# Source counting split into two halves with key staging moved later, and mask matmuls issued ahead in the layer-1 attention pipeline

A Trainium2 kernel in raw Bass, reviewed for correctness before it was run.

## The reference

~~~python
import numpy as np
import jax
import jax.numpy as jnp
def _softmax(x, axis=-1):
    return jax.nn.softmax(x, axis=axis)
def _gelu(x):
    return jax.nn.gelu(x, approximate=True)
def _silu(x):
    return jax.nn.silu(x)
def _sigmoid(x):
    return jax.nn.sigmoid(x)
def _layernorm(x, axis=-1, eps=1e-05):
    m = jnp.mean(x, axis=axis, keepdims=True)
    v = jnp.var(x, axis=axis, keepdims=True)
    return (x - m) / jnp.sqrt(v + eps)
def _scatter_add(tgt, idx, src, axis=0):
    return tgt.at[idx].add(src)
def _segment_sum(src, seg, n):
    return jax.ops.segment_sum(src, seg, n)
kernel_name = 'mk_gnn_preln_d2_gnn_r8_329982'
def setup_inputs(seed: int=0):
    np.random.seed(seed)
    _w = jnp.asarray
    def _rec_inputs():
        import jax
        import jax.numpy as jnp
        _gk = jax.random.key(seed)
        x = -0.000202 + 1 * jax.random.normal(jax.random.fold_in(_gk, 1), (6250, 128), jnp.float32)
        _s = jax.random.randint(jax.random.fold_in(_gk, 2), (100000,), 0, 6250, jnp.int32)
        _d = jax.random.randint(jax.random.fold_in(_gk, 3), (100000,), 0, 6250, jnp.int32)
        _loop = jnp.arange(6250, dtype=jnp.int32)
        src = jnp.concatenate([_s, _d, _loop])
        dst = jnp.concatenate([_d, _s, _loop])
        _o = jnp.argsort(dst, stable=True)
        src = src[_o]
        dst = dst[_o]
        edge_attr_128 = 2.93046e-05 + 1.00006 * jax.random.normal(jax.random.fold_in(_gk, 11), (206250, 128), jnp.float32)
        edge_attr_128_n2 = 2.93046e-05 + 1.00006 * jax.random.normal(jax.random.fold_in(_gk, 12), (206250, 128), jnp.float32)
        return (x, src, dst, edge_attr_128, edge_attr_128_n2)
    x, src, dst, edge_attr_128, edge_attr_128_n2 = _rec_inputs()
    def _L0_gnn_setup():
        import jax, jax.numpy as jnp
        import numpy as np
        N = 6250
        E = 100000
        D = 128
        LN_EPS = 1e-05
        key = jax.random.key(seed)
        ks = jax.random.split(key, 6)
        x = jax.random.normal(ks[0], (N, D), dtype=jnp.float32)
        edge_index = jax.random.randint(ks[1], (2, E), 0, N, dtype=jnp.int64)
        W_lin = jax.random.normal(ks[2], (D, D), dtype=jnp.float32) / np.sqrt(D).astype(np.float32)
        W_gcn = jax.random.normal(ks[3], (D, D), dtype=jnp.float32) / np.sqrt(D).astype(np.float32)
        b_gcn = jnp.zeros((D,), dtype=jnp.float32)
        gamma = jnp.ones((D,), dtype=jnp.float32)
        beta = jnp.zeros((D,), dtype=jnp.float32)
        return {'x': x, 'edge_index': edge_index, 'W_lin': W_lin, 'W_gcn': W_gcn, 'b_gcn': b_gcn, 'gamma': gamma, 'beta': beta}
    _L0_gnn_all = _L0_gnn_setup()
    _L0_gnn_in = {k: v for k, v in _L0_gnn_all.items() if k in ('W_lin', 'W_gcn', 'b_gcn', 'gamma', 'beta')}
    del _L0_gnn_all
    def _L1_gnn_setup():
        import jax, jax.numpy as jnp
        import numpy as np
        N, E, DIM, HEADS = (1250, 80000, 128, 4)
        key = jax.random.key(seed)
        ks = jax.random.split(key, 13)
        s = 1.0 / np.sqrt(DIM)
        inp = {'q_nodes': jax.random.normal(ks[0], (N, DIM), jnp.float32), 'k_edges': jax.random.normal(ks[1], (E, DIM), jnp.float32), 'v_edges': jax.random.normal(ks[2], (E, DIM), jnp.float32), 'Wq': jax.random.normal(ks[3], (DIM, DIM), jnp.float32) * s, 'bq': jax.random.normal(ks[4], (DIM,), jnp.float32) * s, 'Wk': jax.random.normal(ks[5], (DIM, DIM), jnp.float32) * s, 'bk': jax.random.normal(ks[6], (DIM,), jnp.float32) * s, 'Wv': jax.random.normal(ks[7], (DIM, DIM), jnp.float32) * s, 'bv': jax.random.normal(ks[8], (DIM,), jnp.float32) * s, 'Wo': jax.random.normal(ks[9], (DIM, DIM), jnp.float32) * s, 'bo': jax.random.normal(ks[10], (DIM,), jnp.float32) * s, 'edge_index': jax.random.randint(ks[11], (2, E), 0, N, jnp.int64)}
        return inp
    _L1_gnn_all = _L1_gnn_setup()
    _L1_gnn_in = {k: v for k, v in _L1_gnn_all.items() if k in ('Wq', 'bq', 'Wk', 'bk', 'Wv', 'bv', 'Wo', 'bo')}
    del _L1_gnn_all
    return {'x': x, 'src': src, 'dst': dst, 'edge_attr_128': edge_attr_128, 'edge_attr_128_n2': edge_attr_128_n2, 'L0_gnn_W_lin': _L0_gnn_in['W_lin'], 'L0_gnn_W_gcn': _L0_gnn_in['W_gcn'], 'L0_gnn_b_gcn': _L0_gnn_in['b_gcn'], 'L0_gnn_gamma': _L0_gnn_in['gamma'], 'L0_gnn_beta': _L0_gnn_in['beta'], 'L1_gnn_Wq': _L1_gnn_in['Wq'], 'L1_gnn_bq': _L1_gnn_in['bq'], 'L1_gnn_Wk': _L1_gnn_in['Wk'], 'L1_gnn_bk': _L1_gnn_in['bk'], 'L1_gnn_Wv': _L1_gnn_in['Wv'], 'L1_gnn_bv': _L1_gnn_in['bv'], 'L1_gnn_Wo': _L1_gnn_in['Wo'], 'L1_gnn_bo': _L1_gnn_in['bo']}
def reference(x, src, dst, edge_attr_128, edge_attr_128_n2, L0_gnn_W_lin, L0_gnn_W_gcn, L0_gnn_b_gcn, L0_gnn_gamma, L0_gnn_beta, L1_gnn_Wq, L1_gnn_bq, L1_gnn_Wk, L1_gnn_bk, L1_gnn_Wv, L1_gnn_bv, L1_gnn_Wo, L1_gnn_bo):
    import jax
    import jax.numpy as jnp
    def _L0_gnn_ref(x, edge_index, W_lin, W_gcn, b_gcn, gamma, beta):
        import jax, jax.numpy as jnp
        import numpy as np
        N = 6250
        E = 100000
        D = 128
        LN_EPS = 1e-05
        n = x.shape[0]
        h = x @ W_lin.T if False else x @ W_lin
        h = h @ W_gcn
        loops = jnp.arange(n, dtype=edge_index.dtype)
        src = jnp.concatenate([edge_index[0], loops])
        dst = jnp.concatenate([edge_index[1], loops])
        deg = jax.ops.segment_sum(jnp.ones_like(dst, dtype=h.dtype), dst, num_segments=n)
        dinv = jnp.where(deg > 0, jax.lax.rsqrt(jnp.maximum(deg, 1e-12)), 0.0)
        norm = dinv[src] * dinv[dst]
        msg = h[src] * norm[:, None]
        out = jax.ops.segment_sum(msg, dst, num_segments=n) + b_gcn
        mu = jnp.mean(out, axis=-1, keepdims=True)
        var = jnp.mean(jnp.square(out - mu), axis=-1, keepdims=True)
        y = (out - mu) * jax.lax.rsqrt(var + LN_EPS) * gamma + beta
        return jax.nn.relu(y)
    def _L1_gnn_ref(q_nodes, k_edges, v_edges, Wq, bq, Wk, bk, Wv, bv, Wo, bo, edge_index):
        import jax, jax.numpy as jnp
        import numpy as np
        N, E, DIM, HEADS = (1250, 80000, 128, 4)
        n, dim = q_nodes.shape
        e = k_edges.shape[0]
        heads = HEADS
        d_head = dim // heads
        scale = d_head ** (-0.5)
        dst = edge_index[0]
        q = (q_nodes @ Wq + bq).reshape(n, heads, d_head)
        k = (k_edges @ Wk + bk).reshape(e, heads, d_head)
        v = (v_edges @ Wv + bv).reshape(e, heads, d_head)
        score = jnp.einsum('ehd,ehd->eh', q[dst], k) * scale
        seg_max = jax.ops.segment_max(score, dst, num_segments=n)
        ex = jnp.exp(score - seg_max[dst])
        denom = jax.ops.segment_sum(ex, dst, num_segments=n)
        attn = ex / denom[dst]
        weighted = (v * attn[..., None]).reshape(e, dim)
        agg = jax.ops.segment_sum(weighted, dst, num_segments=n)
        return agg @ Wo + bo
    edge_index = jnp.stack([src, dst])
    h = jnp.maximum(_layernorm(x, axis=-1), 0.0)
    x = x + _L0_gnn_ref(h, edge_index, L0_gnn_W_lin, L0_gnn_W_gcn, L0_gnn_b_gcn, L0_gnn_gamma, L0_gnn_beta)
    h = jnp.maximum(_layernorm(x, axis=-1), 0.0)
    x = x + _L1_gnn_ref(h, edge_attr_128, edge_attr_128_n2, L1_gnn_Wq, L1_gnn_bq, L1_gnn_Wk, L1_gnn_bk, L1_gnn_Wv, L1_gnn_bv, L1_gnn_Wo, L1_gnn_bo, edge_index)
    return x
_drawn_inputs = setup_inputs
def setup_inputs(seed=0):
    import zlib
    import numpy as np
    out = dict(_drawn_inputs(seed))
    spreads = {'L0_gnn_b_gcn': (0.0, 0.1), 'L0_gnn_gamma': (1.0, 0.2), 'L0_gnn_beta': (0.0, 0.1)}
    factors = {'L1_gnn_bq': 3.803, 'L1_gnn_bk': 8.0}
    for name, (base, spread) in spreads.items():
        noise = np.random.default_rng([zlib.crc32(name.encode()), seed]).standard_normal(out[name].shape)
        drawn = base * np.exp(spread * noise) if base else spread * noise
        out[name] = jnp.asarray(drawn.astype(out[name].dtype))
    for name, factor in factors.items():
        out[name] = (out[name] * factor).astype(out[name].dtype)
    return out
~~~

## The kernel before

This version passed the check below.

Parts that the change does not touch are left out, as marked.

~~~python
from contextlib import ExitStack
import concourse.bass as bass
from concourse import mybir
F32 = mybir.dt.float32
I32 = mybir.dt.int32
BF16 = mybir.dt.bfloat16
F16 = mybir.dt.float16
ALU = mybir.AluOpType
ACT = mybir.ActivationFunctionType
AX_X = mybir.AxisListType.X
P = 128
D = 128
N = 6250
E = 206250
HEADS = 4
DH = D // HEADS
SCALE = float(DH) ** -0.5
EPS = 1e-5
TILES = -(-N // P)
NT = TILES + TILES % 2
SN = P // HEADS
PARTS = P // SN
STILES = -(-N // SN)
W = E // P
TAIL = E - W * P
USED = W + 1
COLS = 1616
SC = 8
GC = 4
GE = GC * P
RING = 4
SGC = 3
SGE = SGC * P
VW = D + 1
def groups(edges, tiles, slots, ring):
    n = -(-(edges + tiles * (slots - 1)) // slots)
    return n + -n % ring
NGD = groups(E, TILES, GE, RING)
PAD_KEY = P * P - 1
BIG = 2.0 ** 100
FLOOR = -1.0e29
JUNK = (COLS - W) * P
NEXT_OUT_OF_ORDER = 63
P_BITS = P.bit_length() - 1
LOADS_W = 13
HC = 16
HOT_STEPS = COLS // HC
ROW = 272
ONE_AT = 2 * D
KEY_AT = 2 * D + 1
STREAMS = 8
KRING = 3
STEPS = -(-USED // STREAMS)
SHORT = STREAMS - (USED - (STEPS - 1) * STREAMS)
LANES = STILES * STREAMS
RANK_BANKS = 4
LANES_BANK = LANES // RANK_BANKS
HIS, LOS = 14, 16
LO_BITS = LOS.bit_length() - 1
SN_BITS = SN.bit_length() - 1
GN = 2
GW = TILES * GN
KW = 64
KW_BITS = KW.bit_length() - 1
KW_NODES = 16
PAD_K = float(KW * KW_NODES - 1)
GROUPS_T = P // GN
QUADS = HC // 4
QUADS_T = GROUPS_T // 4
HOTS_T = GROUPS_T // HC
HOTS = TILES * HOTS_T
HOTS_K = P // HC
KEY_BATCHES = NT * GROUPS_T // P
HG = 6
HM, HN = HG * HIS, HG * LOS
HALF_TILES = STILES // 2
FIRST_STEPS = 136
PART_EDGES = (FIRST_STEPS * STREAMS * P, E - FIRST_STEPS * STREAMS * P)
PART_BASE = (2, 1)
PART_PADS = tuple(n * SGE for n in PART_BASE)
PART_ROWS = (0, PART_EDGES[0] + PART_PADS[0])
PART_ENDS = (PART_EDGES[0], E + PART_PADS[0])
PART_EXTRA = tuple(e // SGE + e // SGE % 2 for e in PART_EDGES)
PART_USUAL = (5, 3)
USUAL = sum(PART_USUAL)
REST = sum(PART_EXTRA) - USUAL
UNITS = 2 * STILES + USUAL
XRING = 4
SLOTS = 12
GSLOTS = 4
COLUMNS = 4
OTHERS = 2
TURNS = 3
POOL_STEPS = (110, 136)
SENT_BY = ((0, 0), (56, 38), (STEPS, 114))
LATE = POOL_STEPS[1] + KRING
KEY_RING = 3
AMONG = 3
BATCH_T, GSTS = 10, 4
ROWS_EVERY = 23 / 8
AHEAD = {"l1_summed": 2}
FUSED = 1
# ... lines 103 to 105 left out
X_OVERWRITTEN = -(-3 * COLS // D)
SHIFT_STEPS = -(-(NT * PARTS + 4 * HEADS) // STREAMS)
# ... lines 108 to 110 left out
assert HIS * LOS >= STILES and HIS % 2 == 0 and HM <= P and HALF_TILES * 2 == STILES and all(n % 2 == 0 and n <= 1024 for n in PART_EXTRA) and REST % XRING == 0
def stream(s):
    return s * (STEPS - 1) + max(s - SHORT, 0), STEPS - (s < SHORT)
def need(eng, sem, count):
# ... lines 115 to 159 left out
def load(nc, m, sp):
# ... lines 161 to 170 left out
    for n in ("b_gcn", "gamma", "beta", "bo"):
        sp.dma_start(m["w"][n][:, :], m["arg"][n].rearrange("(a d) -> a d", a=1).to_broadcast([P, D])).then_inc(m["w_loaded"], 16)
    load_x(m, sp)
    for end, pads in zip(PART_ENDS, PART_PADS):
# ... lines 175 to 184 left out
def constants(nc, m, pool):
    c = Chain(pool, m["pool_chain"])
    pool.memset(m["raw"]["src"][:, :], PAD_KEY).then_inc(m["paddings"], 1)
    for t in ("iota_l", "ruler"):
        last = pool.iota(m[t][:, :], [[1, m[t].shape[1]]], base=0, channel_multiplier=0, allow_small_or_imprecise_dtypes=True)
# ... lines 190 to 226 left out
    pool.affine_select(out=m["whole_eights"][:, :], in_=m["whole_eights"][:, :], compare_op=ALU.is_ge, fill=0.0, base=N // 8 - 1,
                       pattern=[[-1, P // 8]], channel_multiplier=-(P // 8))
    for first, n, wide in ((0, GROUPS_T, GN), (GROUPS_T, P // 8, 8)):
        part = m["members"][:, first:first + n]
        c(pool.affine_select(out=part, in_=part, compare_op=ALU.is_ge, fill=0.0, base=0, pattern=[[-wide, n]], channel_multiplier=1))
        c(pool.affine_select(out=part, in_=part, compare_op=ALU.is_ge, fill=0.0, base=wide - 1, pattern=[[wide, n]], channel_multiplier=-1))
    c(pool.affine_select(out=m["out_b"][:, :], in_=m["out_b"][:, :], compare_op=ALU.not_equal, fill=-BIG, base=0,
                         pattern=[[-1, P]], channel_multiplier=1))
    c(pool.affine_select(out=m["headmask"][:, :], in_=m["headmask"][:, :], compare_op=ALU.is_ge, fill=0.0, base=0,
# ... lines 236 to 243 left out
def tile_groups(dve, c, totals, gc, base, ng, ngi, first, end):
    c(dve.tensor_scalar(ng, totals, float(gc * P - 1), None, ALU.add))
    c(dve.tensor_copy(ngi, ng))
    c(dve.tensor_scalar(ngi, ngi, P.bit_length() - 1, None, ALU.arith_shift_right))
    c(dve.tensor_copy(ng, ngi))
    c(dve.tensor_scalar(ng, ng, float(-(-2 ** 13 // gc)), None, ALU.mult))
    c(dve.tensor_copy(ngi, ng))
    c(dve.tensor_scalar(ngi, ngi, 13, None, ALU.arith_shift_right))
# ... lines 252 to 254 left out
    c(dve.memset(first, 0.0))
    c(dve.tensor_tensor_scan(end, ng, first, 0.0, ALU.add, ALU.add))
    c(dve.tensor_tensor(first, end, ng, ALU.subtract))
def source_counts(nc, m, dve, c):
    whole, tiles = m["whole"], m["tiles"]
    c(dve.tensor_scalar(whole, m["raw"]["src"][:, :], SN_BITS + LO_BITS, None, ALU.arith_shift_right))
    for w in range(2):
        last = dve.tensor_copy(m["his"][:, :, w], whole)
    c(last)
    c(dve.tensor_scalar(whole, m["raw"]["src"][:, :], SN_BITS, None, ALU.arith_shift_right))
    c(dve.tensor_copy(tiles, whole))
    c(dve.tensor_scalar(whole, whole, LOS - 1, None, ALU.bitwise_and))
    for w in range(2):
        last = dve.tensor_copy(m["los"][:, :, w], whole)
    c(last)
    c(dve.memset(m["keys_t"][:, STEPS - 1, :, :], float(PAD_KEY)))
    for first, end in ((0, SHORT), (SHORT, STREAMS)):
        at, n = stream(first)
        for w in range(2):
            dve.tensor_copy(m["keys_t"][:, 0:n, first:end, w], tiles[:, at:at + (end - first) * n].rearrange("p (s i) -> p i s", i=n))
        dve.tensor_copy(m["sources"][:, 0:n, first:end], m["raw"]["src"][:, at:at + (end - first) * n].rearrange("p (s i) -> p i s", i=n))
    for q in range(STREAMS):
        first, n = stream(q)
        k = q % 2
        need(dve, m["src_hot_read"], q - 1)
        for hot_n, key, wide in (("hot_hi", "his", HIS), ("hot_lo", "los", LOS)):
            last = dve.tensor_tensor(m[hot_n][k][:, 0:n, :].rearrange("p c (l w) -> p c l w", w=2),
                                     m["iota_l"][:, 0:wide].rearrange("p (a l w) -> p a l w", a=1, w=2).to_broadcast([P, n, wide // 2, 2]),
                                     in_pairs(m[key][:, first:first + n, :], wide), ALU.is_equal)
        last.then_inc(m["src_hot"], 1)
    dve.wait_ge(m["consts"], 2)
    c(dve.tensor_reduce(m["delta"][:, :], m["ident"][0:HM, 0:HM].rearrange("p (c h) -> p h c", h=HIS), AX_X, ALU.add))
    half = STREAMS // 2
    for part in range(2):
        for h in range(2):
            dve.wait_ge(m["src_hot_read"], half * (h + 1))
            c(dve.tensor_tensor(m["own"][:, part * 2 + h, :, :, :].rearrange("p s c l -> p (s c) l"),
                                m["bank"][part * 2 + h][0:HM, 0:half * HN].rearrange("p (x l) -> p x l", l=LOS),
                                column(m["same"][0:HM, :, :].rearrange("p s c -> p (s c)"), [HM, half * HG, LOS]), ALU.mult))
    c(dve.tensor_reduce(m["own_lo"][:, :, :], m["own"][:, :, :, :, :].rearrange("p h s c l -> p (h s) l c"), AX_X, ALU.add))
    shape = [HM, 2 * STREAMS, HIS, LOS]
    dve.tensor_tensor(m["spread"][:, :, :, :], m["own_lo"][:, :, :].rearrange("p s (a l) -> p s a l", a=1).to_broadcast(shape),
                      m["delta"][:, :].rearrange("p (a h b) -> p a h b", a=1, b=1).to_broadcast(shape), ALU.mult).then_inc(m["spread_ready"], 1)
    tile_hots(m, dve, 0)
    dve.wait_ge(m["src_counted"], 1)
    part_base(m, dve, c, 0).then_inc(m["row_base_ready"], 1)
def tile_hots(m, dve, i):
    dve.tensor_tensor(m["among"][i % AMONG].rearrange("p (s t w) -> p s t w", s=STREAMS, w=2),
                      m["ruler"][:, :].rearrange("p (a t w) -> p a t w", a=1, w=2).to_broadcast([P, STREAMS, STILES // 2, 2]),
                      in_pairs(m["keys_t"][:, i, :, :], STILES), ALU.is_equal).then_inc(m["hot_ready"], 1)
def part_base(m, dve, c, part):
    n, base = STILES, (m["row_base"], m["second_base"])[part]
    total, start, end = (m[t][:, part, :] for t in ("cnt_s", "start_s", "end_s"))
    c(dve.memset(base[:, 0, :], 0.0))
    for q in range(STREAMS):
        at = q % 2 * HIS * LOS
        c(dve.tensor_tensor(base[:, q + 1, :] if q < STREAMS - 1 else total, base[:, q, :],
                            m["bank"][part * STREAMS // 2 + q // 2][:, at:at + n], ALU.add))
    c(dve.memset(end, 0.0))
    c(dve.tensor_tensor_scan(start, total, end, 0.0, ALU.add, ALU.add))
    c(dve.tensor_tensor(start, start, total, ALU.subtract))
    if part:
        c(dve.tensor_scalar(start, start, float(PART_ROWS[1]), None, ALU.add))
    return dve.tensor_tensor(base[:, :, :], base[:, :, :], row_of(start, [P, STREAMS, n]), ALU.add)
def second_rows(m, dve, c):
    c(part_base(m, dve, c, 1))
    for b in range(RANK_BANKS):
        one = slice(P // RANK_BANKS * b, P // RANK_BANKS * b + 1)
        last = dve.tensor_copy(m["second_row"][one, :], m["second_base"][one, :, :].rearrange("p s t -> p (s t)")[:, b * LANES_BANK:(b + 1) * LANES_BANK])
    last.then_inc(m["row_base_ready"], 1)
    dve.wait_ge(m["row_base_ready"], 2)
def count_sources(nc, m, pe):
    half = STREAMS // 2
    for q in range(STREAMS):
        _, n = stream(q)
        k, at = q % 2, q % half * HN
        pe.wait_ge(m["src_hot"], q + 1)
        for part, (begin, end) in enumerate(((0, FIRST_STEPS), (FIRST_STEPS, n))):
            for g in range(begin, end, HG):
                j = min(HG, end - g)
                last = pe.matmul(m["bank"][part * 2 + q // half][0:j * HIS, at:at + j * LOS], m["hot_hi"][k][:, g:g + j, :].rearrange("p c h -> p (c h)"),
                                 m["hot_lo"][k][:, g:g + j, :].rearrange("p c l -> p (c l)"), start=(q % half == 0 and g == begin), stop=True, skip_group_check=True)
        last.then_inc(m["src_hot_read"], 1)
def spread_sums(nc, m, pe):
    pe.wait_ge(m["spread_ready"], 1)
    for q in range(0, 2 * STREAMS, 2):
        last = pe.matmul(m["bank"][q // 2][:, 0:2 * HIS * LOS], m["ones"][0:HM, :], m["spread"][:, q:q + 2, :, :].rearrange("p s h l -> p (s h l)"),
                         start=True, stop=True)
    last.then_inc(m["src_counted"], 1)
    pe.wait_ge(m["row_base_ready"], 1)
def prepare_weights(nc, m, pe):
    pe.wait_ge(m["w_loaded"], 16 * LOADS_W)
    for k, n in enumerate(("Wk", "Wv", "W_lin")):
        last = pe.transpose(m["bank"][4][:, k * D:(k + 1) * D], m["w"][n][:, :], m["ident"][:, :])
    last.then_inc(m["w_transposed"], 1)
    pe.wait_ge(m["wT_ready"], 1)
    pe.matmul(m["bank"][5][:, 0:D], m["w_linT"][:, :], m["w"]["W_gcn"][:, :], start=True, stop=True).then_inc(m["w12_summed"], 1)
    pe.wait_ge(m["scaled_q"], 2)
    pe.matmul(m["bank"][6][:, :], m["wvT"][:, :], m["wo_heads"][:, :, :].rearrange("p h d -> p (h d)"), start=True, stop=True)
    pe.matmul(m["bank"][7][:, 0:D], m["bv_rows"][:, :], m["w"]["Wo"][:, :], start=True, stop=True).then_inc(m["wvo_summed"], 1)
    pe.wait_ge(m["w12_ready"], 1)
    pe.wait_ge(m["wvo_ready"], 1)
def group_lists(nc, m, dve, c, part, stage):
    n, groups_in, base = STILES, PART_EXTRA[part], float(PART_BASE[part])
    total, start, end = (m[t][:, part, :] for t in ("cnt_s", "start_s", "end_s"))
    first, adj, step = (m[t][part] for t in ("first_s", "adj_s", "step_s"))
    steps_s, of_tile, past, at_f = (m[t][part] for t in ("steps_s", "of_tile_s", "past_s", "at_sf"))
    if stage == 0:
        dve.wait_ge(m["row_base_ready"], 2)
        at = part * (UNITS - STILES)
        c(dve.tensor_scalar(m["at_si"][:, at:at + n], start, float(PART_ENDS[part]), None, ALU.min))
        tile_groups(dve, c, total, SGC, base, step, m["ngi"][:, 0:n], first, end)
        c(dve.scalar_tensor_tensor(out=adj, in0=first, scalar=-float(SGE), in1=start, op0=ALU.mult, op1=ALU.add))
        c(dve.tensor_scalar(adj, adj, base * SGE, None, ALU.add))
        c(dve.memset(step, 0.0))
        c(dve.tensor_tensor(step[:, 0:n - 1], adj[:, 1:n], adj[:, 0:n - 1], ALU.subtract))
        for k in range(2):
            half = slice(k * HALF_TILES, (k + 1) * HALF_TILES)
            for values, to in ((end, 0), (step, 1)):
                c(dve.scalar_tensor_tensor(out=m["tot_s"][part], in0=values[:, half], scalar=1.0, in1=m["ident"][:, 0:HALF_TILES], op0=ALU.mult, op1=ALU.mult,
# ... lines 375 to 379 left out
    if stage == 1:
        dve.wait_ge(m["steps_s_ready"], part + 1)
        c(dve.tensor_scalar(at_f, m["iota_s"][:, 0:groups_in], float(SGE), adj[:, 0:1], ALU.mult, ALU.add))
        dve.wait_ge(m["lists_summed"], part + 1)
        usual, half = PART_USUAL[part], groups_in // 2
# ... lines 385 to 394 left out
        for begin, end_, to in ((0, usual, before), (usual, groups_in, rest)):
            to += STILES if to < USUAL else UNITS - USUAL
            c(dve.tensor_scalar(m["at_si"][:, to:to + end_ - begin], at_f[:, begin:end_], float(PART_ENDS[part]), None, ALU.min))
        dve.tensor_scalar(m["many_s"][:, part:part + 1], m["end_s"][:, part, n - 1:n], float(usual), None, ALU.is_gt).then_inc(m["lists_read"], 1)
        if part:
            dve.wait_ge(m["lists_read"], 2)
# ... lines 401 to 448 left out
def load_rows(m, eng, i, loaded):
    rows, u = m["kv"][0:P * W, :].rearrange("(p j) w -> p j w", j=W), i % KRING
    need(eng, m["rows_sent"][u], sent_before(i))
    if i < STEPS - 1:
        for first, end in ((0, SHORT), (SHORT, STREAMS)):
            at, n = stream(first)
            eng.dma_start(m["ring"][:, u, first:end, 0:2 * D], rows[:, at + i:at + i + (end - first - 1) * n + 1:n, :]).then_inc(loaded[u], 16)
    else:
        at, n = stream(SHORT)
        eng.dma_start(m["ring"][:, u, SHORT:STREAMS - 1, 0:2 * D], rows[:, at + i:at + i + (STREAMS - SHORT - 2) * n + 1:n, :]).then_inc(loaded[u], 16)
        eng.dma_start(m["ring"][0:TAIL, u, STREAMS - 1, 0:2 * D], m["kv"][P * W:E, :]).then_inc(loaded[u], 16)
def scatter_rows(m, pool, i, paced):
    u, first = i % KRING, STREAMS - columns(i)
    for j in (i + 1,) if LATE <= i + 1 < STEPS else ():
        v, at = j % KRING, STREAMS - columns(j)
        need(pool, m["rows_sent"][v], sent_before(j))
        pool.tensor_copy(m["ring"][:, v, at:STREAMS, KEY_AT:KEY_AT + 1], m["sources"][:, j, at:STREAMS].rearrange("p (s a) -> p s a", a=1)).then_inc(m["keys_ready"], 1)
    pool.wait_ge(m["places_ready"], i + 1)
    if i < LATE:
# ... lines 468 to 471 left out
    for k in range(first, STREAMS):
# ... lines 473 to 476 left out
        pool.indirect_dma_start(out=m["table_s"], out_offset=bass.IndirectOffsetOnAxis(ap=m["place"][0:n, i, k:k + 1], axis=0),
                                in_=m["ring"][0:n, u, k, :], in_offset=None).then_inc(m["rows_sent"][u], 16)
def scatter_stage(nc, m):
    SORT_LISTS, LN, DEGREES, DEG_RATE, FEATURES = 6, 9, 16, 4, 17
    DEGREES_END = DEGREES - (-HOT_STEPS // DEG_RATE) + 1
    STARTS = DEGREES_END + 1
    SPLIT = STARTS + 1
    FIRST_HOT = STARTS + 3
# ... lines 485 to 489 left out
    def degree_batches(i):
        return range(min(max((i - DEGREES) * DEG_RATE, 0), HOT_STEPS), min(max((i + 1 - DEGREES) * DEG_RATE, 0), HOT_STEPS))
    def early(of, i):
        return range(of(i).start, max(of(i).start, of(i).stop - 2))
    def late(of, i):
        return range(early(of, i - 1).stop, of(i).start) if i > 0 else range(0)
    def keys_before(j):
# ... lines 497 to 585 left out
    def gpsimd(pool):
        pool.memset(m["ring"][:, :, :, ONE_AT:], 1.0).then_inc(m["ones_ready"], 1)
        pool.wait_ge(m["ones_ready"], 1)
        for i in range(POOL_STEPS[0]):
# ... lines 590 to 599 left out
    def vector(dve):
# ... lines 601 to 728 left out
        def add_up(t):
            dve.wait_ge(m["tile_summed"], t + 1)
            dve.tensor_reduce(m["acc"][:, t, :], m["bank"][6 + t % 2][:, 0:3 * D].rearrange("p (k d) -> p d k", k=3), AX_X, ALU.add).then_inc(m["tile_added"], 1)
        for i in range(STEPS):
            rank(i)
# ... lines 734 to 751 left out
    def tensor(pe):
# ... lines 753 to 806 left out
        def start_sums(i):
            if i == DEGREES_END:
# ... lines 809 to 812 left out
                pe.matmul(flat[:, 64:64 + n], m["ones"][:, :], m["cnt"][:, 0:n], start=False, stop=True, skip_group_check=True)
                pe.matmul(flat[0:TILES, 128:128 + wide], m["cnt"][:, 0:TILES], m["members"][:, :], start=False, stop=True, skip_group_check=True).then_inc(m["sums_d"], 1)
            if i == STARTS:
                pe.wait_ge(m["flag_in_ready"], 1)
                pe.matmul(flat[0:1, 256:259], m["ones"][:, 0:1], m["flag_in"][:, :], start=False, stop=True, skip_group_check=True).then_inc(m["flags_summed"], 1)
        def groups(j):
            b = keys_before(j)
# ... lines 820 to 897 left out
def general_stage(nc, m):
# ... lines 899 to 921 left out
    def gpsimd(pool):
        pool.wait_ge(m["flags_ready"], 1)
        with pool.If(out_of_order(m, pool) > 0):
            pool.wait_ge(m["tile_added"], TILES)
            pool.memset(m["raw"]["dst"][:, :], PAD_KEY).then_inc(m["padded_d"], 1)
            pool.memset(m["empty"][:, :, 0:1], 0)
            pool.memset(m["empty"][:, :, 1:2], PAD_KEY).then_inc(m["padded_d"], 1)
            pool.wait_ge(m["g_ready"], 1)
            pool.memset(m["mask"][:, :].bitcast(I32), PAD_KEY).then_inc(m["padded_d"], 1)
            pool.iota(m["tile_numbers"][:, :], [[1, NT]], base=0, channel_multiplier=0, allow_small_or_imprecise_dtypes=True)
            pool.iota(m["iota_d"][:, :], [[1, NGD]], base=0, channel_multiplier=0, allow_small_or_imprecise_dtypes=True)
# ... lines 933 to 1032 left out
def nodes_stage(nc, m):
# ... lines 1034 to 1182 left out
    def tensor(pe):
# ... lines 1184 to 1201 left out
        pe.matmul(m["bank"][7][:, P:P + HEADS], m["hT"][:, 0, :], m["key_bias"][:, :], start=True, stop=True, skip_group_check=True)
        pe.matmul(m["bank"][7][:, P + HEADS:P + HEADS + 1], m["hT"][:, 1, :], m["w"]["bq"][:, 0:1], start=True, stop=True, skip_group_check=True).then_inc(m["w12_summed"], 1)
        pe.wait_ge(m["w12_ready"], 2)
        turn(0)
# ... lines 1206 to 1213 left out
    return {"gpsimd": gpsimd, "sync": sync, "vector": vector, "scalar": scalar, "tensor": tensor}
def unit(n):
    if n < STILES:
        return "first", n, 2
# ... lines 1218 to 1226 left out
LOADS = [sum(slot(n) == u for n in range(UNITS)) for u in range(SLOTS)]
# ... lines 1228 to 1236 left out
def turn_numbers():
# ... lines 1238 to 1242 left out
    for kind, n in order:
        numbers[kind, n] = at
        at += unit(n)[2]
    return numbers
def layer1_stage(nc, m):
    turned, sums = m["bank"][0:TURNS], m["bank"][3]
    scores = m["banks"][:, 4:8, :].rearrange("p b c -> p (b c)")
    number = turn_numbers()
    def ring(n, size):
        return n % size
    def of_scores(n):
        at = 1024 * (n % 2) if unit(n)[0] == "first" else 512 * (n % 2)
        return scores[:, at:at + unit(n)[2] * SGE]
    def of_sums(n):
        return sums if unit(n)[0] == "first" or n % 2 == 0 else m["bank"][6]
    def halves(n):
        return [((groups_before(n) + h) % 2) for h in range(unit(n)[2])]
    def sync(sp):
        def rows(n):
            kind, t, wide = unit(n)
            at, = registers(nc, mybir.EngineType.SP, (m["at_si"][0:1, n:n + 1], PART_ENDS[0 if kind == "first" else 1]))
            u, k = slot(n), groups_before(n)
            if k + wide > SLOTS:
                sp.wait_ge(m["l1_summed"], unit_of(k + wide - 1 - SLOTS) + 1)
            sp.dma_start(m["kv_rows"][:, u:u + wide, :, :].rearrange("p u c w -> p (u c) w"),
                         in_partitions(m["table_s"][bass.ds(at, wide * SGE), :])).then_inc(m["l1_loaded"][u], 16)
        def matrices(n):
            kind, t, wide = unit(n)
            u = ring(n, GSLOTS)
            if kind == "extra":
                t, = registers(nc, mybir.EngineType.SP, (m["tile_si"][0:1, t:t + 1], STILES - 1))
            need(sp, m["scored"], n - (GSLOTS - 1))
            source = m["G_dram"][bass.ds(t * P, P), :] if kind == "extra" else m["G_dram"][t * P:(t + 1) * P, :]
            sp.dma_start(m["G"][:, u, :], source).then_inc(m["G_loaded"][u], 16)
        for u in range(KRING):
            sp.wait_ge(m["rows_sent"][u], sent_before(FIRST_STEPS + (u - FIRST_STEPS) % KRING))
        for v in range(GSTS):
            sp.wait_ge(m["G_stored"][v], len(range(v, NT, GSTS)) * 16)
        sp.wait_ge(m["x_stored"], NT // BATCH_T * 16)
        for n in range(UNITS):
            if n == STILES:
                for i in range(STEPS, STEPS + KRING):
                    sp.wait_ge(m["rows_sent"][i % KRING], sent_before(i))
            rows(n)
            matrices(n)
            if n == STILES + USUAL:
                sp.dma_start(m["x_again"][:, :, :], node_tiles(m["x_dram"])).then_inc(m["x_reloaded"], 16)
        with sp.If(sp.value_load(m["used_i"][0:1, 0:1], min_val=0, max_val=2) > 0):
            sp.wait_ge(m["l1_summed"], UNITS)
            def rest(i, u, r):
                at, = registers(nc, mybir.EngineType.SP, (m["at_si"][0:1, bass.ds(i + UNITS, 1)], PART_ENDS[1]))
                t, = registers(nc, mybir.EngineType.SP, (m["tile_si"][0:1, bass.ds(i + USUAL, 1)], STILES - 1))
                apart(m, sp, m["l1_summed"], i + UNITS - (XRING - 1))
                sp.dma_start(m["kv_rows"][:, u, :, :], in_partitions(m["table_s"][bass.ds(at, SGE), :])).then_inc(m["l1_loaded"][u], 16)
                apart(m, sp, m["scored"], i + UNITS - (XRING - 1))
                sp.dma_start(m["G"][:, u, :], m["G_dram"][bass.ds(t * P, P), :]).then_inc(m["G_loaded"][u], 16)
            steps(sp, rest, 0, REST // XRING, XRING)
    def gpsimd(pool):
        for i in range(POOL_STEPS[1], STEPS):
            scatter_rows(m, pool, i, ("l1_summed", ROWS_EVERY, POOL_STEPS[1]))
            if POOL_STEPS[1] < i < STEPS - KRING + 1:
                load_rows(m, pool, i + KRING - 1, m["late_loaded"])
    def tensor(pe):
        def score(n):
            out, wide = of_scores(n), unit(n)[2]
            pe.wait_ge(m["l1_hot"], n + 1)
            need(pe, m["exp_ready"], n - 1)
            for j in range(wide * SGC):
                pe.matmul(out[:, j * P:(j + 1) * P], m["others"][:, ring(n, OTHERS), j, :], m["out_b"][:, :], start=(j % 4 == 0), stop=False, skip_group_check=True)
            pe.wait_ge(m["copied"], number["keys", n] + wide)
            pe.wait_ge(m["G_loaded"][ring(n, GSLOTS)], 16 * (n // GSLOTS + 1))
            keys = m["kT"][:, :, :].rearrange("p h e -> p (h e)")[:, halves(n)[0] * SGE:(halves(n)[0] + wide) * SGE]
            for first in range(0, wide * SGE, 4 * P):
                end = min(first + 4 * P, wide * SGE)
                last = pe.matmul(out[:, first:end], m["G"][:, ring(n, GSLOTS), :], keys[:, first:end], start=False, stop=True, skip_group_check=True)
            last.then_inc(m["scored"], 1)
        def keys(n):
            pe.wait_ge(m["l1_loaded"][slot(n)], 16 * loads_of(n))
            for h in range(unit(n)[2]):
                e = number["keys", n] + h
                need(pe, m["copied"], e - (TURNS - 1))
                for j in range(SGC):
                    last = pe.transpose(turned[e % TURNS][:, j * P:(j + 1) * P], m["kv_rows"][:, slot(n) + h, j, 0:D], m["ident"][:, :])
                last.then_inc(m["turned"], 1)
        def weights(n):
            pe.wait_ge(m["exp_ready"], n + 1)
            for h, of in enumerate(halves(n)):
                e = number["weights", n] + h
                need(pe, m["copied"], e - (TURNS - 1))
                for j in range(SGC):
                    last = pe.transpose(turned[e % TURNS][:, j * P:(j + 1) * P], m["ex"][:, of, j * P:(j + 1) * P], m["ident"][:, :])
                last.then_inc(m["turned"], 1)
        def add_up(n):
            need(pe, m["l1_added"], n if n <= STILES else n - 1)
            wide, out = unit(n)[2], of_sums(n)[:, 0:VW]
            for h, of in enumerate(halves(n)):
                pe.wait_ge(m["copied"], number["weights", n] + h + 1)
                for j in range(SGC):
                    last = pe.matmul(out, m["exT"][:, of, j * P:(j + 1) * P], m["kv_rows"][:, slot(n) + h, j, D:D + VW],
                                     start=(h == 0 and j == 0), stop=(h == wide - 1 and j == SGC - 1))
            last.then_inc(m["l1_summed"], 1)
        pe.wait_ge(m["G_ready"], NT)
        keys(0)
        for n in range(UNITS):
            score(n)
            for kind, i in turns(n):
                if kind == "keys":
                    keys(i)
                else:
                    weights(i)
            for i in summed_after(n):
                add_up(i)
        weights(UNITS - 1)
        add_up(UNITS - 2)
        add_up(UNITS - 1)
        with pe.If(pe.value_load(m["used_i"][0:1, 0:1], min_val=0, max_val=2) > 0):
            pe.wait_ge(m["l1_added"], UNITS)
            rest_on_tensor(m, pe)
    def scalar(act):
        def keys(n):
            for h, of in enumerate(halves(n)):
                e = number["keys", n] + h
                need(act, m["scored"], unit_of(groups_before(n) + h - 2) + 1 if n > 0 else 0)
                act.wait_ge(m["turned"], e + 1)
                nc.scalar.copy(m["kT"][:, of, :], turned[e % TURNS][:, 0:SGE]).then_inc(m["copied"], 1)
        def weights(n):
            for h, of in enumerate(halves(n)):
                e = number["weights", n] + h
                need(act, m["l1_summed"], unit_of(groups_before(n) + h - 2) + 1 if n > 0 else 0)
                act.wait_ge(m["turned"], e + 1)
                nc.scalar.copy(m["exT"][:, of, :], turned[e % TURNS][:, 0:SGE]).then_inc(m["copied"], 1)
        def exponentials(n):
            of, wide = halves(n)[0], unit(n)[2]
            u = ring(n, COLUMNS)
            act.wait_ge(m["max_ready"], n + 1)
            if unit(n)[0] != "first":
                need(act, m["l1_added"], n - (COLUMNS - 1))
                nc.scalar.activation(m["decay"][:, u:u + 1], m["drop"][:, u:u + 1], ACT.Exp).then_inc(m["decay_ready"], 1)
            nc.scalar.activation(m["ex"][:, :, :].rearrange("p h e -> p (h e)")[:, of * SGE:(of + wide) * SGE], of_scores(n), ACT.Exp,
                                 bias=m["shift"][:, u:u + 1]).then_inc(m["exp_ready"], 1)
        keys(0)
        for n in range(UNITS):
# ... lines 1385 to 1393 left out
    def vector(dve):
        def hot(n):
# ... lines 1396 to 1400 left out
            one_hot(dve, m["others"][:, ring(n, OTHERS), 0:chunks, :], row_of(m["iota_h"][:, :], [P, 1, P]),
                    m["kv_rows"][:, slot(n):slot(n) + wide, :, KEY_AT:KEY_AT + 1].rearrange("p u c a -> p (u c) a"),
                    first, [P, chunks, P], ALU.not_equal).then_inc(m["l1_hot"], 1)
        def maxima(n):
            kind, t, wide = unit(n)
# ... lines 1406 to 1408 left out
            dve.wait_ge(m["scored"], n + 1)
            dve.tensor_reduce(gmax, of_scores(n), AX_X, ALU.max).then_inc(m["reduced"], 1)
            if kind == "extra":
                c, mx = m["shifts"][:, bass.ds(tiles[t], 1)], m["mx"][:, 0, bass.ds(tiles[t], 1)]
# ... lines 1413 to 1471 left out
def rest_on_tensor(m, pe):
    trK, scores, trE, sums = m["bank"][0:2], m["bank"][2:4], m["bank"][4:6], m["bank"][6:8]
    def score(i, u, r):
        k = u % 2
        pe.wait_ge(m["l1_hot"], i + 1 + UNITS)
        pe.wait_ge(m["exp_ready"], i - 1 + UNITS)
        for j in range(SGC):
            pe.matmul(scores[k][:, j * P:(j + 1) * P], m["others"][:, k, j, :], m["out_b"][:, :], start=(j == 0), stop=False, skip_group_check=True)
        pe.wait_ge(m["xkT_ready"], i + 1)
        pe.wait_ge(m["G_loaded"][u], r * 16 + 16 * (UNITS // GSLOTS + 1))
        pe.matmul(scores[k][:, 0:SGE], m["G"][:, u, :], m["kT"][:, k, :], start=False, stop=True, skip_group_check=True).then_inc(m["scored"], 1)
    def keys(i, u, r):
        pe.wait_ge(m["l1_loaded"][u], r * 16 + 16 * (LOADS[u] + 1))
# ... lines 1485 to 1488 left out
    def weights(i, u):
        pe.wait_ge(m["exp_ready"], i + 1 + UNITS)
        need(pe, m["xeT_ready"], i - 1)
        for j in range(SGC):
# ... lines 1493 to 1514 left out
def rest_on_scalar(nc, m, act):
# ... lines 1516 to 1524 left out
    def exponentials(i, u):
# ... lines 1526 to 1528 left out
        need(act, m["xe_transposed"], i - 1)
        nc.scalar.activation(m["ex"][:, u % 2, :], scores[u % 2][:, 0:SGE], ACT.Exp, bias=m["shift"][:, u:u + 1]).then_inc(m["exp_ready"], 1)
    def body(i, u, r):
        if not (isinstance(i, int) and i == REST - 1):
# ... lines 1533 to 1539 left out
def rest_on_vector(nc, m, dve):
    scores, sums = m["bank"][2:4], m["bank"][6:8]
    tiles = {}
    def hot(i, u, r):
        dve.wait_ge(m["l1_loaded"][u], r * 16 + 16 * (LOADS[u] + 1))
        dve.wait_ge(m["scored"], i - 1 + UNITS)
        one_hot(dve, m["others"][:, u % 2, 0:SGC, :], row_of(m["iota_h"][:, :], [P, 1, P]), m["kv_rows"][:, u, :, KEY_AT:KEY_AT + 1],
                m["node_s"][:, bass.ds(i + USUAL, 1)], [P, SGC, P], ALU.not_equal).then_inc(m["l1_hot"], 1)
    def maxima(i, u, t):
        at = slice(u, u + 1)
        dve.wait_ge(m["exp_ready"], i - (XRING - 1) + UNITS)
        apart(m, dve, m["scored"], i + 1 + UNITS)
        dve.tensor_reduce(m["gmax"][:, at], scores[u % 2][:, 0:SGE], AX_X, ALU.max).then_inc(m["reduced"], 1)
        c, mx = m["shifts"][:, bass.ds(t, 1)], m["mx"][:, 1, bass.ds(t, 1)]
        dve.wait_ge(m["max_ready"], i + UNITS)
# ... lines 1555 to 1586 left out
def output_stage(nc, m):
# ... lines 1588 to 1594 left out
    def vector(dve):
# ... lines 1596 to 1601 left out
        c(dve.reciprocal(m["rl"][:, :], m["rl"][:, :]))
        def own(i, u):
            need(dve, m["a_transposed"], i - 1)
            dve.tensor_tensor(m["y"][:, u, :, :], m["agg"][:, bass.ds(i * PARTS, PARTS), 0:D],
# ... lines 1606 to 1689 left out
SEMAPHORES = """
# ... lines 1691 to 1705 left out
SEMAPHORE_RINGS = {"l0_tab": RING, "l0_gathered": RING, "l1_loaded": SLOTS, "rows_loaded": KRING, "late_loaded": KRING, "rows_sent": KRING, "keys_gathered": KEY_RING,
                   "G_stored": GSTS, "q_ready": 2, "x_again_loaded": 2, "G_loaded": GSLOTS, "staged_d": 2, "scattered_d": 2}
EMPTY = COLS // 2
def gnn_kernel(nc, x, src, dst, kv, W_lin, W_gcn, b_gcn, gamma, beta, Wq, bq, Wk, bk, Wv, bv, Wo, bo, out):
# ... lines 1710 to 1712 left out
    m["table_d"] = nc.dram_tensor("table_d", (NGD * GE + JUNK, 2), I32).ap()
    m["table_k"] = nc.dram_tensor("table_k", (E + P, 2), F16).ap()
    m["table_s"] = nc.dram_tensor("table_s", (E + sum(PART_PADS), ROW), F32).ap()
    m["x_dram"] = nc.dram_tensor("x_dram", (NT * P, D), F32).ap()
    m["g_dram"] = nc.dram_tensor("g_dram", (NT * P, D), F32).ap()
    m["G_dram"] = nc.dram_tensor("G_dram", (NT * PARTS * P, P), F32).ap()
    with ExitStack() as whole:
        def place(stack, name, shape, dt=F32):
            return stack.enter_context(nc.sbuf_tensor(name, shape, dt))
        for name in SEMAPHORES:
            m[name] = whole.enter_context(nc.semaphore(name))
        for name, n in SEMAPHORE_RINGS.items():
            m[name] = [whole.enter_context(nc.semaphore(f"{name}{i}")) for i in range(n)]
        m["banks"] = whole.enter_context(nc.psum_tensor("bank", [P, 8, 512], F32))
# ... lines 1727 to 1858 left out
_VECTORS = {"W_lin": "L0_gnn_W_lin", "W_gcn": "L0_gnn_W_gcn", "b_gcn": "L0_gnn_b_gcn", "gamma": "L0_gnn_gamma",
            "beta": "L0_gnn_beta", "Wq": "L1_gnn_Wq", "bq": "L1_gnn_bq", "Wk": "L1_gnn_Wk", "bk": "L1_gnn_bk",
            "Wv": "L1_gnn_Wv", "bv": "L1_gnn_bv", "Wo": "L1_gnn_Wo", "bo": "L1_gnn_bo"}
def kernel(**inputs):
# ... lines 1863 to 1871 left out
    for name, value in host.items():
        a = _np.ascontiguousarray(value)
        arrays[f"in_{name}"] = a
        args[name] = nc.dram_tensor(f"in_{name}", a.shape, _mybir.dt.from_np(a.dtype), kind="ExternalInput").ap()
    args["out"] = nc.dram_tensor("out", (N, D), F32, kind="ExternalOutput").ap()
# ... lines 1877 to 1880 left out
~~~

## The change

The change shortens the serial head of the source sort. The spread sums are produced and counted one part at a time, so the first row bases need only half of the work, and the copies into `keys_t` and `sources` run on the Vector engine while TensorE sums. In layer 1 the mask matmuls of a unit are issued while its keys are being transposed, or before the previous sums, so that TensorE does not wait for them at the start of `score`. The sync queue also postpones its wait for the last scattered rows until the first unit that reads the second part of the table.

~~~diff
--- before.py
+++ after.py
@@ -266,14 +266,8 @@
     c(dve.tensor_scalar(whole, whole, LOS - 1, None, ALU.bitwise_and))
     for w in range(2):
         last = dve.tensor_copy(m["los"][:, :, w], whole)
     c(last)
-    c(dve.memset(m["keys_t"][:, STEPS - 1, :, :], float(PAD_KEY)))
-    for first, end in ((0, SHORT), (SHORT, STREAMS)):
-        at, n = stream(first)
-        for w in range(2):
-            dve.tensor_copy(m["keys_t"][:, 0:n, first:end, w], tiles[:, at:at + (end - first) * n].rearrange("p (s i) -> p i s", i=n))
-        dve.tensor_copy(m["sources"][:, 0:n, first:end], m["raw"]["src"][:, at:at + (end - first) * n].rearrange("p (s i) -> p i s", i=n))
     for q in range(STREAMS):
         first, n = stream(q)
         k = q % 2
         need(dve, m["src_hot_read"], q - 1)
@@ -290,12 +284,20 @@
             dve.wait_ge(m["src_hot_read"], half * (h + 1))
             c(dve.tensor_tensor(m["own"][:, part * 2 + h, :, :, :].rearrange("p s c l -> p (s c) l"),
                                 m["bank"][part * 2 + h][0:HM, 0:half * HN].rearrange("p (x l) -> p x l", l=LOS),
                                 column(m["same"][0:HM, :, :].rearrange("p s c -> p (s c)"), [HM, half * HG, LOS]), ALU.mult))
-    c(dve.tensor_reduce(m["own_lo"][:, :, :], m["own"][:, :, :, :, :].rearrange("p h s c l -> p (h s) l c"), AX_X, ALU.add))
-    shape = [HM, 2 * STREAMS, HIS, LOS]
-    dve.tensor_tensor(m["spread"][:, :, :, :], m["own_lo"][:, :, :].rearrange("p s (a l) -> p s a l", a=1).to_broadcast(shape),
-                      m["delta"][:, :].rearrange("p (a h b) -> p a h b", a=1, b=1).to_broadcast(shape), ALU.mult).then_inc(m["spread_ready"], 1)
+    shape = [HM, STREAMS, HIS, LOS]
+    for part in range(2):
+        of = slice(part * STREAMS, (part + 1) * STREAMS)
+        c(dve.tensor_reduce(m["own_lo"][:, of, :], m["own"][:, 2 * part:2 * part + 2, :, :, :].rearrange("p h s c l -> p (h s) l c"), AX_X, ALU.add))
+        dve.tensor_tensor(m["spread"][:, of, :, :], m["own_lo"][:, of, :].rearrange("p s (a l) -> p s a l", a=1).to_broadcast(shape),
+                          m["delta"][:, :].rearrange("p (a h b) -> p a h b", a=1, b=1).to_broadcast(shape), ALU.mult).then_inc(m["spread_ready"], 1)
+    c(dve.memset(m["keys_t"][:, STEPS - 1, :, :], float(PAD_KEY)))
+    for first, end in ((0, SHORT), (SHORT, STREAMS)):
+        at, n = stream(first)
+        for w in range(2):
+            dve.tensor_copy(m["keys_t"][:, 0:n, first:end, w], tiles[:, at:at + (end - first) * n].rearrange("p (s i) -> p i s", i=n))
+        dve.tensor_copy(m["sources"][:, 0:n, first:end], m["raw"]["src"][:, at:at + (end - first) * n].rearrange("p (s i) -> p i s", i=n))
     tile_hots(m, dve, 0)
     dve.wait_ge(m["src_counted"], 1)
     part_base(m, dve, c, 0).then_inc(m["row_base_ready"], 1)
 def tile_hots(m, dve, i):
@@ -316,8 +318,9 @@
     if part:
         c(dve.tensor_scalar(start, start, float(PART_ROWS[1]), None, ALU.add))
     return dve.tensor_tensor(base[:, :, :], base[:, :, :], row_of(start, [P, STREAMS, n]), ALU.add)
 def second_rows(m, dve, c):
+    dve.wait_ge(m["src_counted"], 2)
     c(part_base(m, dve, c, 1))
     for b in range(RANK_BANKS):
         one = slice(P // RANK_BANKS * b, P // RANK_BANKS * b + 1)
         last = dve.tensor_copy(m["second_row"][one, :], m["second_base"][one, :, :].rearrange("p s t -> p (s t)")[:, b * LANES_BANK:(b + 1) * LANES_BANK])
@@ -335,13 +338,14 @@
                 last = pe.matmul(m["bank"][part * 2 + q // half][0:j * HIS, at:at + j * LOS], m["hot_hi"][k][:, g:g + j, :].rearrange("p c h -> p (c h)"),
                                  m["hot_lo"][k][:, g:g + j, :].rearrange("p c l -> p (c l)"), start=(q % half == 0 and g == begin), stop=True, skip_group_check=True)
         last.then_inc(m["src_hot_read"], 1)
 def spread_sums(nc, m, pe):
-    pe.wait_ge(m["spread_ready"], 1)
     for q in range(0, 2 * STREAMS, 2):
+        pe.wait_ge(m["spread_ready"], q // STREAMS + 1)
         last = pe.matmul(m["bank"][q // 2][:, 0:2 * HIS * LOS], m["ones"][0:HM, :], m["spread"][:, q:q + 2, :, :].rearrange("p s h l -> p (s h l)"),
                          start=True, stop=True)
-    last.then_inc(m["src_counted"], 1)
+        if q + 2 in (STREAMS, 2 * STREAMS):
+            last.then_inc(m["src_counted"], 1)
     pe.wait_ge(m["row_base_ready"], 1)
 def prepare_weights(nc, m, pe):
     pe.wait_ge(m["w_loaded"], 16 * LOADS_W)
     for k, n in enumerate(("Wk", "Wv", "W_lin")):
@@ -1279,9 +1283,9 @@
         for v in range(GSTS):
             sp.wait_ge(m["G_stored"][v], len(range(v, NT, GSTS)) * 16)
         sp.wait_ge(m["x_stored"], NT // BATCH_T * 16)
         for n in range(UNITS):
-            if n == STILES:
+            if n == STILES + PART_USUAL[0]:
                 for i in range(STEPS, STEPS + KRING):
                     sp.wait_ge(m["rows_sent"][i % KRING], sent_before(i))
             rows(n)
             matrices(n)
@@ -1302,14 +1306,18 @@
             scatter_rows(m, pool, i, ("l1_summed", ROWS_EVERY, POOL_STEPS[1]))
             if POOL_STEPS[1] < i < STEPS - KRING + 1:
                 load_rows(m, pool, i + KRING - 1, m["late_loaded"])
     def tensor(pe):
+        def masks(n):
+            out = of_scores(n)
+            pe.wait_ge(m["l1_hot"], n + 1)
+            need(pe, m["exp_ready"], n - 1)
+            for j in range(unit(n)[2] * SGC):
+                pe.matmul(out[:, j * P:(j + 1) * P], m["others"][:, ring(n, OTHERS), j, :], m["out_b"][:, :], start=(j % 4 == 0), stop=False, skip_group_check=True)
         def score(n):
             out, wide = of_scores(n), unit(n)[2]
-            pe.wait_ge(m["l1_hot"], n + 1)
-            need(pe, m["exp_ready"], n - 1)
-            for j in range(wide * SGC):
-                pe.matmul(out[:, j * P:(j + 1) * P], m["others"][:, ring(n, OTHERS), j, :], m["out_b"][:, :], start=(j % 4 == 0), stop=False, skip_group_check=True)
+            if n == 0:
+                masks(n)
             pe.wait_ge(m["copied"], number["keys", n] + wide)
             pe.wait_ge(m["G_loaded"][ring(n, GSLOTS)], 16 * (n // GSLOTS + 1))
             keys = m["kT"][:, :, :].rearrange("p h e -> p (h e)")[:, halves(n)[0] * SGE:(halves(n)[0] + wide) * SGE]
             for first in range(0, wide * SGE, 4 * P):
@@ -1323,8 +1331,10 @@
                 need(pe, m["copied"], e - (TURNS - 1))
                 for j in range(SGC):
                     last = pe.transpose(turned[e % TURNS][:, j * P:(j + 1) * P], m["kv_rows"][:, slot(n) + h, j, 0:D], m["ident"][:, :])
                 last.then_inc(m["turned"], 1)
+                if h == 0 and n > 0 and unit(n)[0] == "first":
+                    masks(n)
         def weights(n):
             pe.wait_ge(m["exp_ready"], n + 1)
             for h, of in enumerate(halves(n)):
                 e = number["weights", n] + h
@@ -1349,8 +1359,10 @@
                 if kind == "keys":
                     keys(i)
                 else:
                     weights(i)
+            if n + 1 < UNITS and unit(n + 1)[0] != "first":
+                masks(n + 1)
             for i in summed_after(n):
                 add_up(i)
         weights(UNITS - 1)
         add_up(UNITS - 2)
~~~

## The check

The check is the build for the chip, then a run in the instruction-level simulator with its race detector on. The run must end, and the outputs must be finite and agree with the reference within bounds. The ways it can end:

A. it passes
B. a data race: two accesses to the same memory (SBUF, PSUM or DRAM) that nothing orders, a PSUM bank conflict among them
C. a semaphore race: a wait that different increments can meet, or an increment or clear that is not ordered with a wait and can change what the wait sees
D. deadlock or hang: instructions wait on each other for ever, whether the build finds the cycle, the simulator stops, or the run times out
E. NaN or inf turns up in an output or on the way
F. wrong values: finite, but they differ from the reference by more than the check allows
G. a read of memory that was never written or still holds another tile's data, or an access out of bounds
H. the build refuses the kernel: no space, an operand or instruction that the hardware rules do not allow, or a check of the builder such as low-precision accumulation
I. the chip stops the program with an error

## The review, before the run

**Spread sums.** DVE reads banks 0–3 in the `own` loops. Each of those ops is chained by `c(...)`, and all four precede the first `spread_ready` increment, so PE may overwrite banks 0–3 after `spread_ready` reaches 1.
- PE waits for `q // STREAMS + 1`, which is 1 for q=0..6 and 2 for q=8..14. DVE increments exactly twice.
- `src_counted` is incremented after q=6 and after q=14. `part_base` 0 reads banks 0–3 after value 1. `second_rows` reads banks 4–7 after its new wait for 2.
- While DVE builds part 1 of `own_lo` and `spread`, PE reads the disjoint part 0. Safe.

**Moved key staging.** This block deserves the least trust. The copies into `keys_t` and `sources` carry no `c(...)` and no increment. In the old place the `src_hot` loop and many chained ops followed them, and each wait on a later DVE completion also covered the copies.

Now the next instruction after the last copy is `tile_hots(m, dve, 0)`. It reads `in_pairs(m["keys_t"][:, 0, :, :], STILES)` and begins with no wait. With STEPS=202 and SHORT=4, row 0 is written by the copies for streams 0–3 and 4–7, with w=0 and 1. The only chained op here is the `memset` of row STEPS-1, which precedes the copies. `dve.wait_ge(m["src_counted"], 1)` comes after the read.

So a DVE write and a DVE read of the same bytes have only program order between them. The Trainium skill's VectorE page says that the drain after a DVE op does not make a same-engine read-after-write safe and that a semaphore is wanted. It also reports that one intervening DVE op removed the effect on silicon. Here the final `sources` copy does lie between the last `keys_t` copy and the read, so the chip might return the right keys. A detector built on semaphore order would still report it. The rest of the kernel chains even trivial DVE dependencies, as in `part_base` and `tile_groups`.

A second exposure is that `tiles` and `raw["src"]` are now read later, and `sources` is written later. Any hidden waiter on `src_hot`, `spread_ready` or `src_counted` that relied on the old order would also race.

**Masks.** For n=1..195 `masks(n)` sits in `keys(n)`. For n≥196 it follows the turns of n-1, and unit 0 keeps it in `score`. Each unit gets it once.
- First-part scores alternate between banks 4–5 and 6–7. `exp_ready >= n-1` means the exponentials of n-2 have finished, so the pair is free. Later units alternate banks 4 and 5 under the same rule.
- `start=(j % 4 == 0)` clears at j=0 and j=4, which are the bank boundaries. The transposes in banks 0–2 do not touch these banks.
- `others` has two slots. `scored` still follows both the masks and the key matmuls, so reuse of a slot is still guarded.
- Deadlock: `keys(n)` now stops between its halves for `l1_hot` n+1 and `exp_ready` n-1. If ACT runs the exponentials of n-2 before copying keys n, and DVE builds the hot of n before the add that needs a later `add_up`, no cycle forms. Those lines are hidden, so some risk remains.

**Row waits.** The units after 195 are five part-0 extras, 196–200. Their starts are clamped to `PART_ENDS[0]`, and 384 rows fit in the 768 pad rows, so they do not touch part 1. FIRST_STEPS rows were already awaited. The wait moved to n=201 is sound.

**Numerics, shapes.** The same sums and copies are made, and the slices match [HM, 8, HIS, LOS].

Chances: A 0.17, B 0.67, C 0.02, D 0.06, E 0.01, F 0.03, G 0.03, H 0.01, I 0.00.

Forecast: B.

## The result

The version failed with a data race.

~~~text
RaceCondition: Single-core race (core 0)
READ(keys_t) without proper synchronization with prior op WRITE(keys_t) which is DVE instruction #35, but this READ is only synchronized with DVE instructions through #34.
Prior Instruction I-223 : DVE TensorCopy wait:S[dve_chain]>=14 out=[dt.bfloat16@keys_t_set:[[3232, 128], [16, 201], [2, 4]]] in=[dt.float32@parts_set+3232:[[9600, 128], [1, 201], [201, 4]]] 
Current Instruction I-229 : DVE TensorTensor out=[dt.bfloat16@among_all_set:[[4704, 128], [1, 1568]]] in=[dt.bfloat16@ruler_set:[[196, 128], [0, 8], [1, 196]], dt.bfloat16@keys_t_set:[[3232, 128], [2, 8], [0, 98], [1, 2]]] op=AluOpType.is_equal  update:S[hot_ready]++1
~~~

## The repair

A later version passed the same check. Against the failing version:

~~~diff
--- before.py
+++ after.py
@@ -290,19 +290,19 @@
         of = slice(part * STREAMS, (part + 1) * STREAMS)
         c(dve.tensor_reduce(m["own_lo"][:, of, :], m["own"][:, 2 * part:2 * part + 2, :, :, :].rearrange("p h s c l -> p (h s) l c"), AX_X, ALU.add))
         dve.tensor_tensor(m["spread"][:, of, :, :], m["own_lo"][:, of, :].rearrange("p s (a l) -> p s a l", a=1).to_broadcast(shape),
                           m["delta"][:, :].rearrange("p (a h b) -> p a h b", a=1, b=1).to_broadcast(shape), ALU.mult).then_inc(m["spread_ready"], 1)
     c(dve.memset(m["keys_t"][:, STEPS - 1, :, :], float(PAD_KEY)))
     for first, end in ((0, SHORT), (SHORT, STREAMS)):
         at, n = stream(first)
         for w in range(2):
             dve.tensor_copy(m["keys_t"][:, 0:n, first:end, w], tiles[:, at:at + (end - first) * n].rearrange("p (s i) -> p i s", i=n))
-        dve.tensor_copy(m["sources"][:, 0:n, first:end], m["raw"]["src"][:, at:at + (end - first) * n].rearrange("p (s i) -> p i s", i=n))
+        c(dve.tensor_copy(m["sources"][:, 0:n, first:end], m["raw"]["src"][:, at:at + (end - first) * n].rearrange("p (s i) -> p i s", i=n)))
     tile_hots(m, dve, 0)
     dve.wait_ge(m["src_counted"], 1)
     part_base(m, dve, c, 0).then_inc(m["row_base_ready"], 1)
 def tile_hots(m, dve, i):
     dve.tensor_tensor(m["among"][i % AMONG].rearrange("p (s t w) -> p s t w", s=STREAMS, w=2),
                       m["ruler"][:, :].rearrange("p (a t w) -> p a t w", a=1, w=2).to_broadcast([P, STREAMS, STILES // 2, 2]),
                       in_pairs(m["keys_t"][:, i, :, :], STILES), ALU.is_equal).then_inc(m["hot_ready"], 1)
 def part_base(m, dve, c, part):
     n, base = STILES, (m["row_base"], m["second_base"])[part]
~~~

## Why

The fault is in the moved block of `source_counts`. The six copies into `keys_t` and `sources` now stand directly before `tile_hots(m, dve, 0)`. None of the six passes through `c(...)` and none has a `then_inc`. `tile_hots` reads `in_pairs(m["keys_t"][:, i, :, :], STILES)` with i = 0 and waits for nothing first. The next wait, `dve.wait_ge(m["src_counted"], 1)`, comes after the read.

**Which instructions the message names.** W is 206250 // 128 = 1611, so USED is 1612, STEPS is 202 and SHORT is 4. Streams 0 to 3 hold 201 steps each. The prior instruction writes `[16, 201], [2, 4]` with no offset, so it is the copy with first = 0 and w = 0.

Its wait is `dve_chain` at 14. The chained ops of the function up to there are:
- six in the preparation of `his`, `tiles` and `los`;
- one for `delta`;
- four for `own`;
- two for `own_lo`;
- one `memset` of row STEPS - 1.

That makes 14, so the last chained op before the copies is the `memset`.

The DVE numbering agrees. There are 8 preparation ops, 16 `tensor_tensor` ops in the q loop, 1 for `delta`, 4 for `own` and 4 for `own_lo` with `spread`, which is 33. The `memset` is then #34 and the first copy #35. The read is therefore "only synchronized with DVE instructions through #34". I-223 to I-228 are the six copies and I-229 is `tile_hots`. The detector names the first uncovered writer; the other three `keys_t` copies lie after #34 as well.

**Why the old place was safe.** The copies were followed by the q loop, then `c(...)` on `delta`, the four `own` ops and `own_lo`. A DVE wait on any of those completions also covered the earlier copies, because the detector counts "through" an instruction. The move left the copies after the last chained op that precedes `tile_hots` and put no new one between them and that read.

**The repair.** One line changes: the copy into `sources` is wrapped in `c(...)`. It runs twice. The second time is the last op before `tile_hots`, so the wait that follows covers all six copies. The chain sits on the `sources` copy rather than on a `keys_t` copy, and it works because a later DVE completion covers earlier DVE instructions. Judged by the `dve_chain` wait in the message, this puts a semaphore wait between write and read, so it orders the two and does not merely quiet the detector. By the same arithmetic the wrap in the first trip is not needed; a version with only the last copy chained is not run.

**What has nothing to do with it.** The repaired version keeps the split of `spread_sums`, the new wait in `second_rows`, the moved `rows_sent` wait and the early `masks`, and it passes. Those parts stand under this check.

**Not settled.** Lines of `Chain` are left out, so how it places its wait is inferred from the message. No run shows wrong values from the missing wait.

## On a chip

Probably only the checker objects here, but nothing guarantees it. The Trainium skill's VectorE page says the drain after an op does not make a same-engine read-after-write safe, and reports stale tails between two consecutive ops that went away with one intervening DVE op. In this code the last `sources` copy lies between the last `keys_t` copy and the read; no chip run is shown.

## The review in hindsight

The review was right, in both the letter and the place. The deciding step was to ask what stands between the moved copies and their first reader: "The only chained op here is the `memset` of row STEPS-1, which precedes the copies", together with the remark that the `src_counted` wait "comes after the read". It also explained why the old place had been covered by later chained ops, and it kept the silicon question apart from what a semaphore-based detector reports.

One loose end stayed open. The "second exposure" about hidden waiters was raised without being traced, and the passing repair shows that no separate cure was needed there under this check.

## What to carry to other kernels

When a block of unchained writes is moved, look for the semaphore wait that used to cover it and check that a wait on a completion that covers the last write still comes before the first read; a wait on an earlier op does not count. Code that was safe only because chained ops happened to follow it loses that cover when it is moved next to its reader. This holds on one engine too: program order on the Vector engine did not satisfy the detector. Where a later completion covers earlier ops of the engine, one chained op at the end of the block is the place to look for.
